# A change to a kernel

A Trainium2 kernel in raw Bass for eight cores. Each change is traced through the code before it is run; then its result is given, and at the end why.

## The inputs

From the reference program:

~~~python
kernel_name = 'mk_audio_tower_d1_tok_aud1d768_r4_ddd79c'
~~~

The reference program's inputs, by name, type and shape, before any split over the cores:

~~~text
x: float32 [8, 120000]
L0_tok_conv_w0: float32 [128, 1, 10]
L0_tok_ln_g0: float32 [128]
L0_tok_ln_b0: float32 [128]
L0_tok_conv_w1: float32 [128, 128, 3]
L0_tok_ln_g1: float32 [128]
L0_tok_ln_b1: float32 [128]
L0_tok_conv_w2: float32 [128, 128, 3]
L0_tok_ln_g2: float32 [128]
L0_tok_ln_b2: float32 [128]
L0_tok_conv_w3: float32 [128, 128, 3]
L0_tok_ln_g3: float32 [128]
L0_tok_ln_b3: float32 [128]
L0_tok_conv_w4: float32 [128, 128, 3]
L0_tok_ln_g4: float32 [128]
L0_tok_ln_b4: float32 [128]
L0_tok_conv_w5: float32 [128, 128, 2]
L0_tok_ln_g5: float32 [128]
L0_tok_ln_b5: float32 [128]
L0_tok_conv_w6: float32 [128, 128, 2]
L0_tok_ln_g6: float32 [128]
L0_tok_ln_b6: float32 [128]
L0_tok_fln_g: float32 [128]
L0_tok_fln_b: float32 [128]
L0_tok_proj_w: float32 [128, 192]
L0_tok_proj_b: float32 [192]
L0_attn_w_qkv: float32 [576, 192]
L0_attn_w_proj: float32 [192, 192]
L0_attn_b_proj: float32 [192]
L0_ffn_gate_weight: float32 [8, 192]
L0_ffn_gate_bias: float32 [8]
L0_ffn_w1: float32 [8, 128, 192]
L0_ffn_w2: float32 [8, 192, 128]
L0_ffn_w3: float32 [8, 128, 192]
L0_ffn_sw1: float32 [128, 192]
L0_ffn_sw2: float32 [192, 128]
L0_ffn_sw3: float32 [128, 192]
~~~

## The kernel

This version passes the check below. Parts that the changes do not touch are left out, as marked.

~~~python
import math
from contextlib import ExitStack
import numpy as np
import concourse.bass as bass
from concourse import mybir
f32 = mybir.dt.float32
f16 = mybir.dt.float16
bf16 = mybir.dt.bfloat16
i32 = mybir.dt.int32
ACT = mybir.ActivationFunctionType
ALU = mybir.AluOpType
AX = mybir.AxisListType
CH = 128
BATCH, POS_ALL = 8, 374
CORES = 8
POS = -(-POS_ALL // CORES)
POS_PAD = POS + 1
SAMPLES = 320
X_ALL = 120000
TAPS = [10, 3, 3, 3, 3, 2, 2]
STEP0 = 4096
LAYER_COLS = [STEP0 >> l for l in range(6)]
STEPS = BATCH * POS_PAD * 64 // STEP0
BN = 6
EPS_SUM = CH * 1e-5
ROOT_CH = math.sqrt(CH)
QUAD, HALF = 4, 2
COLS = 512
XROWS = HALF * TAPS[0] * QUAD
SROWS = 3 * TAPS[0] * QUAD
X_LEN = STEP0 * (STEPS + 2) + 8
FRONT_SIZES = {"mask": XROWS, "chunk_sum": 8, "w0": CH, "w0_rows": QUAD * CH, "take_high": 1}
FRONT_COLS = sum(FRONT_SIZES.values())
FRONT_ENDS = np.cumsum(list(FRONT_SIZES.values())).tolist()
FRONT = {name: slice(end - size, end) for (name, size), end in zip(FRONT_SIZES.items(), FRONT_ENDS)}
# ... lines 36 to 38 left out
G0, G1, G2, G3 = range(4)
FIRST = {G0: 1, G1: 1, G2: 1, G3: 2}
LAST = {G0: STEPS, G1: STEPS, G2: STEPS, G3: STEPS + 3}
UNITS = [("L0", 6), ("L0", 7), (G2, 0), (G2, 1), ("L0", 0), ("L0", 1), (G0, 0), ("L0", 2), (G0, 1), ("L0", 3),
         (G1, 0), ("L0", 4), (G1, 1), ("L0", 5), (G3, 0), (G3, 1)]
BEHIND = [1] * 4 + [0] * 12
UNIT = {kind: u for u, kind in enumerate(UNITS)}
BANK = [0, 1, 2, 0, 1, 2, 0, 1, 2, 0, 1, 2, 0, 1, 2, 1]
STAGE = [u % 4 for u in range(16)]
VECTOR_CASTS = [[], [UNIT[G2, 1]], [], [], [UNIT[G3, 0]]]
VECTOR_HIGH = [u for place in VECTOR_CASTS for u in place]
TILES = {G0: [(1, t) for t in range(8)], G1: [(1, t) for t in range(8, 16)],
         G2: [(2, t) for t in range(8)],
         G3: [(3, t) for t in range(4)] + [(4, 0), (4, 1), (5, 0)]}
YPAIR = {G0: 0, G1: 1, G3: 0, G2: 1}
SPLIT_STEPS = {STEPS + 1: [0, 1, 2, 3, 4], STEPS + 2: [5, 6]}
JOIN_STEP, JOIN_GROUPS, JOIN_AT = 2, (G0, G1), (2,)
FILL = {"layer 3 gelu": 8, "layer 4 norm": 6, "layer 4 gelu": 6, "layer 5 norm": 6, "layer 5 gelu": 6,
        "layer 6 norm": 10, "layer 6 gelu": 2, "last norm": 12, "experts norm": 8, "experts input": 4}
GRAM_OPS, GRAM_FROM = 7, 3
# ... lines 59 to 64 stand in the diff
    return 0 if kind == "L0" else FIRST[kind]
def last_step(kind):
    return STEPS - 1 if kind == "L0" else LAST[kind]
def active(kind, s):
    return first_step(kind) <= s <= last_step(kind)
def layer_active(layer, s):
    return layer not in TAIL_STEPS or TAIL_STEPS[layer][0] <= s <= TAIL_STEPS[layer][1]
def tiles_of(g, s):
    return [(n, layer, t) for n, (layer, t) in enumerate(TILES[g]) if active(g, s) and layer_active(layer, s)]
def half_tiles(g, s, b):
    return [n for n, _, _ in tiles_of(g, s) if n // 4 == b]
def unit_active(u, s):
    kind, b = UNITS[u]
    return active(kind, s) if kind == "L0" else bool(half_tiles(kind, s, b))
def half_order(s):
    return (1, 0) if s > STEPS else (0, 1)
# ... lines 81 to 84 left out
def step_count(g, s):
    return sum(x <= s for x, _ in halves(g))
def halo_made(layer, n):
    kind = HALO_UNIT[layer][0]
    return all(active(kind, s) and layer_active(layer, s) for s in (n - 1, n))
# ... lines 90 to 93 left out
def units_at(n):
    units = [u for u in range(16) if unit_active(u, n - BEHIND[u])]
    return units if n <= STEPS else sorted(units, key=lambda u: (UNITS[u] == (G3, 0), u))
ORDER = [(u, n - BEHIND[u]) for n in range(STEPS + 4) for u in units_at(n)]
def vector_high(u, s):
    return u in VECTOR_HIGH or s > STEPS or (UNITS[u], s) == ((G2, 0), STEPS)
def high_count(u, s):
    return sum(vector_high(*x) == vector_high(u, s) for x in ORDER[:in_order(u, s)])
POOL_UNITS = sum(len(units_at(n)) for n in range(STEPS + 1))
# ... lines 103 to 107 left out
def conv_tower(nc, d, keep):
    lasting, gain_s, WH, WL, H5, M, bias, ones, wt, loads, splits = keep
    ident, gains = lasting[:, 0:128], lasting[:, 128:144]
    ctx = ExitStack()
    with ctx:
        def sb(name, shape, dt=f32):
            return ctx.enter_context(nc.sbuf_tensor(name, shape, dt))
        def ps(name, shape):
            return ctx.enter_context(nc.psum_tensor(name, shape, f32))
        def sem(name):
            return ctx.enter_context(nc.semaphore(name))
        front = sb("front_constants", [128, FRONT_COLS])
        mask = front[0:XROWS, FRONT["mask"]]
        chunk_sum = front[0:XROWS, FRONT["chunk_sum"]]
        w0 = front[0:TAPS[0], FRONT["w0"]]
        w0_rows = front[0:SROWS, FRONT["w0_rows"]].rearrange("p (q c) -> p q c", q=QUAD)
        take_high = front[0:SROWS, FRONT["take_high"]]
        W = sb("conv_w", [128, 16, CH])
        Wsum = sb("conv_w_sum", [128, 16])
        w0sum = sb("w0_sum", [TAPS[0], 1])
        w0c = sb("w0_centred", [TAPS[0], CH])
        row_sum = sb("w0_rows_sum", [SROWS, QUAD])
        row_high = sb("w0_rows_high", [SROWS, QUAD, CH], f16)
        w0_low = sb("w0_rows_low", [SROWS // 3, QUAD, CH], f16)
# ... lines 132 to 138 stand in the diff
        raw = [sb(f"raw_{n}", list(hi.shape)) for n, (_, hi, _) in enumerate(splits)]
        S = sb("windows_stacked", [SROWS, HALF, COLS], f16)
        H = [sb(f"act{l}", [128, 2, LAYER_COLS[l] + 2], f16) for l in range(5)]
        H.append(H5)
        probe = sb("gelu_table_probe", [1, 2])
        p_mean = sb("proj_mean", [128, 1])
# ... lines 145 to 151 left out
        zeros = sb("zeros", [128, 2, 1], f16)
        A = [sb(f"gelu{k}", [128, COLS]) for k in range(4)]
        T = [sb(f"scaled{k}", [128, 8, CH]) for k in range(2)]
        stats = sb("stats", [128, 4, BN])
        roots = {k: [sb(f"rsqrt_{k}_{n}", [128, w]) for n in range(3)] for k, w in (("g", 8), ("x", 32))}
        Y = [ps(f"Y{k}", [128, 8, CH]) for k in range(2)]
        E = [ps(f"E{k}", [128, COLS]) for k in range(3)]
        GB = ps("gram_bank", [128, COLS])
        def root_tiles(k, bank, at, width):
# ... lines 161 to 167 stand in the diff
        lasting_in = sem("lasting_in")
        weights_ready = sem("weights_ready")
        gains_ready = sem("gains_ready")
        w0_centred = sem("w0_centred")
        w0_turned = sem("w0_turned")
        w0_expanded = sem("w0_expanded")
# ... lines 174 to 180 stand in the diff
        proj_t = sem("proj_turned_done")
        proj_k = sem("proj_turns_kept")
        qkv_made = sem("proj_qkv_made")
        bias_cleared = sem("bias_buffers_cleared")
        bias_rounded = sem("bias_high_done")
        raw_in = sem("raw_in")
        mean_ready = sem("conv_w_mean_ready")
        row_mean = sem("w0_rows_mean_ready")
        first_weights = sem("layer_1_weights_ready")
# ... lines 190 to 194 left out
        w_centred = sem("conv_w_centred")
        w_high = sem("conv_w_high_done")
        z_ready = sem("z_ready")
        q_ready = sem("q_ready")
# ... lines 199 to 201 left out
        xn_done = sem("xn_done")
        xhl_done = sem("xhl_done")
        s_in = [sem(f"s_in{j}") for j in range(HALF)]
# ... lines 205 to 208 left out
        scaled = {g: sem(f"scaled{g}") for g in range(4)}
# ... lines 210 to 217 left out
        def every_target(u):
            kind, k = UNITS[u]
            if kind == "L0":
                return [(0, 1 + COLS * k, 0, COLS)]
            if kind == G0:
                return [(1, 1 + COLS * k, 0, COLS)]
            if kind == G1:
                return [(1, 1 + 1024 + COLS * k, 0, COLS)]
            if kind == G2:
                return [(2, 1 + COLS * k, 0, COLS)]
            if k == 0:
                return [(3, 1, 0, COLS)]
# ... lines 230 to 234 left out
        def high_half(eng, u, n):
            s = n - BEHIND[u]
            eng.wait_ge(gelu_done, in_order(u, s))
            kind, part = UNITS[u]
            reader, at = {"L0": (G0 if part < 4 else G1, s), G0: (G2, s - 1), G1: (G2, s - 1),
                          G2: (G3, s), G3: (G3, s)}[kind]
            if at >= FIRST[reader]:
                half = {G2: 0, G3: 1}.get(kind)
                eng.wait_ge(y_ready[reader], step_count(reader, at) if half is None else half_count(reader, at, half))
            for layer, last in enumerate(HALO_UNIT):
                if (kind, part) == last and halo_made(layer, s):
                    eng.wait_ge(halo[layer], halo_count(layer, s))
            for layer, col, c, cols in unit_target(u, s):
                dst, src = act_cols(layer, 0, col, cols, s), A[STAGE[u]][:, c:c + cols]
                if vector_high(u, s):
                    ins = nc.vector.tensor_copy(dst, src)
                else:
                    ins = nc.scalar.activation(dst, src, ACT.Copy)
            ins.then_inc(high_done[vector_high(u, s)], 1)
        join_turns = GB[:, 0:2 * 128 + 2]
        join_q = GB[:, 2 * 128 + 2:2 * 128 + 2 + D]
        join_bias_q = Y[1][:].rearrange("p t c -> p (t c)")[0:BROWS, 0:D]
        join_bias_kv = Y[1][:].rearrange("p t c -> p (t c)")[0:BROWS, COLS:COLS + 2 * D]
# ... lines 258 to 260 left out
        def wait_low(eng, u, s):
            n = in_order(u, s)
            if n > POOL_UNITS:
                eng.wait_ge(tail_low, n - POOL_UNITS)
            else:
                eng.wait_ge(low_done, n)
        def keep_halo(eng, layer, n, reader, count):
            if not halo_made(layer, n):
                return
            eng.wait_ge(y_ready[reader], count)
            wait_low(eng, UNIT[HALO_UNIT[layer]], n - 1)
            last = LAYER_COLS[layer]
            (nc.vector if n > STEPS else nc.gpsimd).tensor_tensor(
                H[layer][:, :, 0:1], H[layer][:, :, last:last + 1], zeros[:], ALU.add).then_inc(halo[layer], 1)
        def low_half(eng, u, n):
            s = n - BEHIND[u]
            eng.wait_ge(high_done[vector_high(u, s)], high_count(u, s))
            ops, done = (nc.vector, tail_low) if n > STEPS else (nc.gpsimd, low_done)
            for layer, col, c, cols in unit_target(u, s):
# ... lines 280 to 295 stand in the diff
                        sp.wait_ge(xhigh, g + 2)
                    if part == 1:
# ... lines 298 to 309 stand in the diff
                        sp.wait_ge(e_ready, in_order(UNIT["L0", 7], n - 1))
                    stack_windows(1, n - 1)
                if not active("L0", n):
# ... lines 313 to 319 stand in the diff
            later += [(dst, src, later_in) for dst, src in loads[JOIN_LOADS:]]
            share = -(-len(later) // STEPS)
            for n in range(STEPS + 1):
# ... lines 323 to 347 stand in the diff
                    last = nc.tensor.matmul(GB[:, n * 8:n * 8 + 8], Q[:, n * 128:n * 128 + 128], chunk_sum,
                                            start=True, stop=True)
                last.then_inc(v_ready, 1)
            def gram_r(g):
                pe.wait_ge(rx_ready, g + 2)
                for n in range(4):
                    last = nc.tensor.transpose(GB[0:XROWS, n * 128:n * 128 + 128], RX[:, n * XROWS:(n + 1) * XROWS],
# ... lines 355 to 362 stand in the diff
                begins = first == 0 if begins is None else begins
                if g == G0 and s == FIRST[G0] and begins:
                    pe.wait_ge(first_weights, 1)
                if g == G2 and s == FIRST[G2] and begins:
                    pe.wait_ge(weights_ready, 1)
                if begins:
                    before, at = {G0: (G3, s - 1), G1: (G2, s - 1), G3: (G0, s), G2: (G1, s)}[g]
                    if step_count(before, at):
                        pe.wait_ge(scaled[before], step_count(before, at))
                if g == G0 and first == 0 and halo_count(0, s - 1):
                    pe.wait_ge(halo[0], halo_count(0, s - 1))
                every = tiles_of(g, s)
                mine = [x for x in every if first <= x[0] < first + count]
                for n, layer, t in mine:
                    at = s if g == G2 else s - 1
                    v = {1: UNIT["L0", t // 2], 2: UNIT[(G0, G1)[t // 4 % 2], t // 2 % 2],
# ... lines 379 to 381 left out
                    taps = TAPS[layer]
                    w = 3 * (layer - 1)
                    src = H[layer - 1]
                    k = 0
                    for tap in range(taps):
                        c = 256 * t + tap
                        for part, wt_part in ((0, WH), (0, WL), (1, WH)):
                            last = nc.tensor.matmul(Y[YPAIR[g]][:, n, :], src[:, part, c:c + 255:2], wt_part[:, w + tap, :],
                                                    start=(k == 0), stop=(k == 3 * taps - 1))
# ... lines 391 to 397 left out
            def turn(g, b, n):
# ... lines 399 to 402 left out
                pe.wait_ge(scaled[g], half_count(g, s, b))
# ... lines 404 to 408 left out
            def layer0(c, n):
                u = UNIT["L0", c]
                s = n - BEHIND[u]
                if not active("L0", s):
                    return
                wait_bank(u, n)
                if s == 0 and c < QUAD:
                    rows = slice(0, SROWS // 3)
                    pe.wait_ge(xhigh, 1)
                    nc.tensor.matmul(E[BANK[u]][:], W0P[rows, c, :], XHL[rows, 0, :], start=True, stop=False)
                    nc.tensor.matmul(E[BANK[u]][:], w0_low[:, c, :], XHL[rows, 0, :], start=False, stop=False)
                    pe.wait_ge(xhl_done, 1)
                    nc.tensor.matmul(E[BANK[u]][:], W0P[rows, c, :], XHL[rows, 1, :], start=False, stop=True).then_inc(e_ready, 1)
# ... lines 422 to 477 left out
            for n in range(STEPS + 1):
                step(n)
            def turn_projection():
                pe.wait_ge(proj_c, 2)
                pe.wait_ge(xhl_done, STEPS + 1)
                pe.wait_ge(scaled[G2], step_count(G2, STEPS))
# ... lines 484 to 490 left out
            def keep_busy(count):
                for _ in range(count):
                    nc.tensor.matmul(Y[0][:, 0:4, :].rearrange("p t c -> p (t c)"), WH[:, 0, :], WH[:, 0:COLS // CH, :].rearrange("p t c -> p (t c)"), start=True, stop=True)
            n = STEPS + 1
# ... lines 495 to 499 left out
            with_qkv(join_q, PT1, PT2, slice(0, D))
            conv(G3, n, 0, 4)
            with_qkv(join_bias_q, PB1, PB2, slice(0, D))
            turn(G3, 1, n)
            with_qkv(join_bias_kv, PB1, PB2, slice(D, 3 * D))
            with_qkv(join_kv, PT1, PT2, slice(D, 3 * D))
            turn(G3, 0, n)
            keep_busy(FILL["layer 3 gelu"])
            n = STEPS + 2
# ... lines 509 to 512 left out
            n = STEPS + 3
# ... lines 514 to 517 left out
        def rsqrt_ops(tiles, source, n, at=0):
            x, xy, a, y0, xs, y1 = (t[:, at:at + n] for t in tiles)
            v = nc.vector
            yield lambda: v.tensor_scalar(x, source, 0.0, EPS_SUM, ALU.max, ALU.add)
            yield lambda: v.tensor_scalar(y0.bitcast(i32), x.bitcast(i32), -0.5, MAGIC, ALU.mult, ALU.add)
            yield lambda: v.tensor_tensor(xy, x, y0, ALU.mult)
            yield lambda: (v.scalar_tensor_tensor(a, xy, NEWTON1[0], y0, ALU.mult, ALU.mult),
                           v.tensor_tensor(xs, x, y0, ALU.mult))[-1]
            yield lambda: (v.scalar_tensor_tensor(y0, a, NEWTON1[1], y0, ALU.add, ALU.mult),
                           v.scalar_tensor_tensor(xy, a, NEWTON1[1], xs, ALU.add, ALU.mult))[-1]
            yield lambda: v.scalar_tensor_tensor(a, xy, NEWTON2[0], y0, ALU.mult, ALU.mult)
            yield lambda: v.scalar_tensor_tensor(y1, a, NEWTON2[1], y0, ALU.add, ALU.mult)
        @block.vector
        def _(dve):
            done = [0]
            def chained(ins):
# ... lines 534 to 545 stand in the diff
                GB[:, 0:TAPS[0]].unsqueeze(1).unsqueeze(3).to_broadcast([128, HALF, TAPS[0], QUAD]),
# ... lines 547 to 555 stand in the diff
                for n, op in enumerate(rsqrt_ops(gram_root, GB[:, 0:32], 32)):
                    if n:
                        dve.wait_ge(gram_link, base + n)
                    yield op().then_inc(gram_link, 1)
                dve.wait_ge(gram_link, base + GRAM_OPS)
                r = gram_root[5].rearrange("p (a q) -> p a q", q=QUAD).unsqueeze(2)
                nc.vector.tensor_copy(RX[:].rearrange("p (a k q) -> p a k q", k=TAPS[0], q=QUAD),
                                      r.to_broadcast([128, 4 * HALF, TAPS[0], QUAD])).then_inc(rx_ready, 1)
            def gram_rsqrt(g):
                for _ in gram_rsqrt_ops(g):
                    pass
            def gram_scale(g):
                dve.wait_ge(r_ready, g + 2)
                if g == 0:
                    dve.wait_ge(e_ready, in_order(UNIT["L0", QUAD - 1], 0))
                for j in range(HALF):
# ... lines 572 to 578 stand in the diff
                nc.vector.tensor_tensor(XHL[:, 1, :], scaled_windows, XHL[:, 0, :], ALU.subtract).then_inc(xhl_done, 1)
            every_square = stats[:].rearrange("p a (t x) -> p (a t) x", x=3)[:, :, 2]
            norm_links = {g: [0] for g in range(4)}
            def statistics(g, s, places, links, count):
                y = Y[YPAIR[g]]
                for p in sorted({n // 2 for n in places}):
                    if 2 * p + 1 in places:
                        pair = y[:, 2 * p:2 * p + 2, :].rearrange("p t c -> p c t")
                    else:
                        pair = y[:, 2 * p, :].unsqueeze(2).to_broadcast([128, CH, 2])
# ... lines 589 to 592 left out
            def scale(g, s, b):
# ... lines 594 to 596 left out
                before, at = {G0: (G3, s - 1), G3: (G0, s), G1: (G2, s - 1), G2: (G1, s)}[g]
# ... lines 598 to 601 left out
                p = slice(places[0], places[-1] + 1)
                nc.vector.tensor_tensor(T[YPAIR[g]][:, p, :], Y[YPAIR[g]][:, p, :],
                                        group_root[g][5][:, p].unsqueeze(2).to_broadcast([128, len(places), CH]),
                                        ALU.mult).then_inc(scaled[g], 1)
# ... lines 606 to 608 left out
            def norm(g, s, and_gram=False, begun=False):
# ... lines 610 to 614 left out
                gram = gram_rsqrt_ops(s) if and_gram else iter(())
                for n, op in enumerate(rsqrt_ops(group_root[g], every_square, 8)):
                    norm_links[g][0] += 1
                    op().then_inc(link[g], 1)
                    if n >= GRAM_FROM:
                        next(gram, None)
# ... lines 621 to 623 left out
                for b in range(2):
                    scale(g, s, b)
                    next(gram, None)
                for _ in gram:
# ... lines 628 to 631 left out
                for op in rsqrt_ops(group_root[g], every_square[:, 4 * b:4 * b + 4], 4, 4 * b):
                    made[0] += 1
                    op().then_inc(links, 1)
                    yield
                    dve.wait_ge(links, made[0])
            def cast(place, n):
# ... lines 638 to 664 stand in the diff
                cast(2, n)
                if active("L0", n):
                    gram_q(n)
                if active(G3, n):
                    norm(G3, n, active("L0", n))
                elif active("L0", n):
                    gram_rsqrt(n)
                cast(3, n)
                if active("L0", n):
                    gram_scale(n)
                if active(G2, n) and n < STEPS:
                    first_statistics(G2, n)
                cast(4, n)
            def centre_projection():
                dve.wait_ge(join_in, 16 * JOIN_LOADS)
                for w, mean, centred in ((wt["proj"], p_mean, Pc), (wt["proj_b"], pb_mean, pbc)):
                    chained(nc.vector.reduce_sum(mean[:], w[:], AX.X))
                    yield
                    chained(nc.vector.tensor_scalar(mean[:], mean[:], -1.0 / D, None, ALU.mult))
                    yield
                    nc.vector.tensor_tensor(centred[:], w[:], mean[:].to_broadcast(list(w.shape)), ALU.add).then_inc(proj_c, 1)
                    yield
                out_bias, low = slice(3 * D, 5 * D), slice(32, BROWS)
                chained(nc.vector.tensor_copy(bias[:, out_bias], wt["out_bias"][:]))
                yield
                nc.vector.tensor_tensor(bias[low, out_bias], wt["out_bias"][low, :], bias[low, out_bias], ALU.subtract)
            join = centre_projection()
            for n in range(STEPS + 1):
                step(n)
            def finish(u, n, between=iter(())):
                if UNITS[u] == (G3, 0):
                    keep_halo(dve, 3, n, G3, half_count(G3, n, 1))
                if UNITS[u] == (G3, 1):
# ... lines 698 to 703 left out
            n = STEPS + 1
            for _ in join:
                pass
            other_links = [0]
            first = norm_half_ops(G2, n - 1, 0, link[G2], norm_links[G2])
            second = norm_half_ops(G2, n - 1, 1, tail_link, other_links)
            for _ in first:
                next(second)
            scale(G2, n - 1, 0)
            for _ in second:
# ... lines 714 to 716 left out
            for _ in range(EARLY_OPS):
# ... lines 718 to 720 left out
            for _ in early:
                pass
            scale(G3, n, 1)
            for _ in norm_half_ops(G3, n, 0, link[G3], norm_links[G3]):
# ... lines 725 to 728 left out
            low = slice(32, BROWS)
            dve.wait_ge(bias_rounded, 2)
            for cols, row in ((slice(D, 3 * D), join_bias_kv), (slice(0, D), join_bias_q)):
                nc.vector.tensor_tensor(bias[low, cols], row[low], bias[low, cols], ALU.subtract)
            norm(G3, n + 1)
            finish(UNIT[G3, 1], n + 1)
            norm(G3, n + 2)
# ... lines 736 to 741 stand in the diff
            nc.scalar.activation(row_high[:], w0_rows, ACT.Copy).then_inc(row_link, 1)
            act.wait_ge(w_centred, 1)
            nc.scalar.activation(WH[:, TAPS[1]:, :], W[:, TAPS[1]:, :], ACT.Copy).then_inc(w_high, 1)
            act.wait_ge(lasting_in, 16)
            nc.scalar.activation(gain_s[:], gains[:, 0:8], ACT.Copy, scale=ROOT_CH).then_inc(gains_ready, 1)
            act.wait_ge(gains_ready, 1)
            act.wait_ge(act_zero, 2)
            def gelu(u, n):
                s = n - BEHIND[u]
                act.wait_ge(e_ready, in_order(u, s))
                prev = previous_user(STAGE, u, n)
                if prev:
                    wait_low(act, prev[0], prev[1])
                for layer, _, c, cols in unit_target(u, s):
                    ins = nc.scalar.activation(A[STAGE[u]][:, c:c + cols], E[BANK[u]][:, c:c + cols], ACT.Gelu,
                                               scale=gain_s[:, layer:layer + 1], bias=gains[:, 8 + layer:9 + layer])
                ins.then_inc(gelu_done, 1)
            def step(n):
                for u in range(16):
                    if unit_active(u, n - BEHIND[u]):
                        gelu(u, n)
                    v, at = (u - 1, n) if u else (15, n - 1)
                    if v not in VECTOR_HIGH and unit_active(v, at - BEHIND[v]):
                        high_half(act, v, at)
            for n in range(STEPS + 1):
                step(n)
            high_half(act, 15, STEPS)
            def split(n):
                act.wait_ge(raw_in, 16 * sum(len(srcs) for srcs, _, _ in splits))
                for k in SPLIT_STEPS.get(n, []):
                    nc.scalar.activation(splits[k][1][:], raw[k][:], ACT.Copy).then_inc(split_high, 1)
            def keep_projection():
                act.wait_ge(proj_t, 1)
                act.wait_ge(bias_cleared, 3)
                for dst, src in ((PT1[:], join_turns[:, 0:128]), (PT2[:], join_turns[0:D2, 128:256]),
                                 (PB1[:, 0:BROWS:32], join_turns[:, 256:257].to_broadcast([128, 2])),
                                 (PB2[:, 0:BROWS:32], join_turns[0:D2, 257:258].to_broadcast([D2, 2]))):
                    nc.scalar.activation(dst, src, ACT.Copy).then_inc(proj_k, 1)
            for n in range(STEPS + 1, STEPS + 4):
                for u in units_at(n):
                    if UNITS[u] == (G3, 1):
                        if n == STEPS + 1:
# ... lines 784 to 788 left out
                if n == STEPS + 1:
                    act.wait_ge(qkv_made, 1)
                    nc.scalar.activation(M[:, 0:D], join_q, ACT.Copy)
                    act.wait_ge(qkv_made, 2)
                    nc.scalar.activation(bias[:, 0:D], join_bias_q, ACT.Copy).then_inc(bias_rounded, 1)
                    act.wait_ge(qkv_made, 3)
                    nc.scalar.activation(bias[:, D:3 * D], join_bias_kv, ACT.Copy).then_inc(bias_rounded, 1)
                    act.wait_ge(qkv_made, 4)
                    nc.scalar.activation(M[:, D:3 * D], join_kv, ACT.Copy)
        @block.gpsimd
        def _(pool):
# ... lines 800 to 802 left out
            nc.gpsimd.memset(H5[:, :, (STEPS + 2) * 128:], 0.0)
# ... lines 804 to 807 left out
            pool.wait_ge(row_mean, 1)
            nc.gpsimd.tensor_tensor(w0_rows, w0_rows, row_sum[:].unsqueeze(2).to_broadcast([SROWS, QUAD, CH]), ALU.add)\
# ... lines 810 to 812 left out
            third = slice(0, SROWS // 3)
            nc.gpsimd.tensor_tensor(w0_low[:], w0_rows[third], row_high[third], ALU.subtract)\
                .then_inc(row_link, 1)
            pool.wait_ge(row_link, 3)
            nc.gpsimd.tensor_tensor(row_high[:], row_high[:], take_high.unsqueeze(2).to_broadcast([SROWS, QUAD, CH]),
                                    ALU.mult).then_inc(row_link, 1)
            pool.wait_ge(row_link, 4)
            nc.gpsimd.tensor_tensor(W0P[:], w0_rows, row_high[:], ALU.add).then_inc(w0_stacked, 1)
            rest = slice(TAPS[1], 16)
            pool.wait_ge(mean_ready, 1)
            nc.gpsimd.tensor_tensor(W[:, rest, :], W[:, rest, :], Wsum[:, rest].unsqueeze(2).to_broadcast([128, 16 - TAPS[1], CH]),
                                    ALU.add).then_inc(w_centred, 1)
            pool.wait_ge(w_high, 1)
            nc.gpsimd.tensor_tensor(WL[:, rest, :], W[:, rest, :], WH[:, rest, :], ALU.subtract).then_inc(weights_ready, 1)
            def step(n):
                for u in units_at(n):
                    kind = UNITS[u]
                    if kind == ("L0", 0):
                        keep_halo(pool, 0, n, G0, step_count(G0, n))
                    if kind == (G0, 0):
                        keep_halo(pool, 1, n, G2, step_count(G2, n - 1))
                    if kind == (G3, 0):
                        keep_halo(pool, 2, n, G3, step_count(G3, n))
                        keep_halo(pool, 3, n, G3, step_count(G3, n))
                    if kind == (G3, 1):
                        keep_halo(pool, 4, n, G3, step_count(G3, n))
                    low_half(pool, u, n)
            for n in range(STEPS + 1):
                step(n)
            for n in sorted(SPLIT_STEPS):
                for k in SPLIT_STEPS[n]:
                    _, hi, lo = splits[k]
                    p = lo.shape[0]
                    pool.wait_ge(split_high, k + 1)
                    nc.gpsimd.tensor_tensor(lo[:], raw[k][0:p], hi[0:p], ALU.subtract)
# ... lines 848 to 850 left out
GPOS = POS_PAD // GROUPS
# ... lines 852 to 854 left out
HEADS, HD = 12, 16
SLOT = 32
CHUNK = 128 // SLOT
CHUNKS = HEADS // CHUNK
VSLOT = 4 * HD
# ... lines 860 to 886 left out
def tokens_part(nc, keep, wt, out, S, link, out_left):
    lasting, gain_s, WH, WL, H5, M, bias, ones = keep
    ident, gains = lasting[:, 0:128], lasting[:, 128:144]
    ctx = ExitStack()
    with ctx:
        def sb(name, shape, dt=f32):
            return ctx.enter_context(nc.sbuf_tensor(name, shape, dt))
        B = [ctx.enter_context(nc.psum_tensor(f"bank{k}", [128, COLS], f32)) for k in range(8)]
# ... lines 895 to 907 left out
        VN = [sb(f"values_normed_halves{k}", [TOK, GROUPS, HEADS, VSLOT], f16) for k in range(2)]
        ident16 = sb("ident_f16", [128, 128], f16)
        Q = sb("queries", [GPOS, GROUPS, HEADS, SLOT])
# ... lines 911 to 948 left out
        def wait_high(eng, n):
            eng.wait_ge(S["ex"], n + 1)
            eng.wait_ge(S["p_high_a" if n in SCALAR_HIGH else "p_high"], sum((u in SCALAR_HIGH) == (n in SCALAR_HIGH) for u in range(n + 1)))
# ... lines 952 to 960 left out
        def wait_hidden_low(eng, n):
            if n in VECTOR_UL:
                eng.wait_ge(S["hid_low_v"], VECTOR_UL.index(n) + 1)
            else:
                eng.wait_ge(S["hid_low"], n + 1)
# ... lines 966 to 968 left out
        def _(pe):
# ... lines 970 to 972 left out
            def turn(src, bank, width, sem_):
# ... lines 974 to 1030 left out
            def query_scores(bank, chunks):
                rows = 64 * len(chunks)
# ... lines 1033 to 1054 left out
            def vv_scores(n):
                g, half, third = UNITS_VV[n]
                bank = VV_BANKS[n % len(VV_BANKS)]
                rows = slice(VSLOT * half, VSLOT * (half + 1))
# ... lines 1059 to 1170 left out
        def _(act):
            A = nc.scalar.activation
# ... lines 1173 to 1180 left out
            for bank, some in ((3, slice(0, 2)), (2, slice(2, 3))):
# ... lines 1182 to 1184 left out
                A(raw[:, some, :], o, ACT.Copy).then_inc(S["v_raw"], 1)
# ... lines 1186 to 1196 left out
            A(KT[0][:], B[0][:, 0:NTOK], ACT.Copy).then_inc(S["kt_s"], 1)
            act.wait_ge(S["vn_f"], 1)
            A(VN[0][:].rearrange("p g h d -> p (g h) d")[:, :, HD:2 * HD], vn[:], ACT.Copy).then_inc(S["vn_h"], 1)
            for c in range(1, CHUNKS):
                act.wait_ge(S["kt"], c + 1)
                A(KT[c][:], B[c][:, 0:NTOK], ACT.Copy).then_inc(S["kt_s"], 1)
# ... lines 1203 to 1206 left out
            for k, p in VT_SCALAR:
                act.wait_ge(S["vt"], 3 * k + p + 1)
                A(VT[k][:, 2 * p:2 * p + 2, :], turned_values(k, p), ACT.Copy).then_inc(S["vt_s"], 1)
            for n in range(len(UNITS_VV)):
# ... lines 1211 to 1218 left out
                for k, rows in enumerate((128, 64)):
                    if n == QX_AT[k]:
                        act.wait_ge(S["s0in"], k + 1)
                        A(S0[0:rows, k, :], S0[0:rows, k, :], ACT.Exp, scale=0.25).then_inc(S["ex0"], 1)
                if n == QW_AT:
                    for g in range(GROUPS):
                        act.wait_ge(S["p0t"], max(g + 1, 2))
                        A(P[0][:, g, :, 0:GPOS], query_weights_turned(g), ACT.Copy).then_inc(S["p0_high"], 1)
            A(tiny[:, 1:2], tiny[:, 0:1], ACT.Sigmoid)
            for g in range(GROUPS):
                act.wait_ge(S["ot"], 2 * (g + 1))
                A(XT1[:, g_cols(g)], B[MIXED_BANKS[g]][:, 0:TOK], ACT.Copy).then_inc(S["ot_s"], 1)
                A(XT2[:, g_cols(g)], B[MIXED_BANKS[g]][0:D2, TOK:2 * TOK], ACT.Copy).then_inc(S["ot_s"], 1)
            for n, some in enumerate((slice(0, 2), slice(2, 3))):
                cols, wide = slice(some.start * TOK, some.stop * TOK), slice(0, (some.stop - some.start) * TOK)
                act.wait_ge(S["yt"], 2 * some.stop)
                A(YH[:, cols], B[NORMED_BANKS[n][0]][:, wide], ACT.Copy).then_inc(S["yh"], 1)
                A(YS[0:D2, cols], B[NORMED_BANKS[n][1]][0:D2, wide], ACT.Copy).then_inc(S["yh"], 1)
            act.wait_ge(S["xn"], GROUPS)
            for n, some in enumerate((slice(0, 2), slice(2, 3))):
                A(h0[:, some, :], B[KEPT[n]][:, 0:(some.stop - some.start) * D].rearrange("p (g d) -> p g d", d=D), ACT.Copy).then_inc(S["h0"], 1)
# ... lines 1240 to 1247 left out
        def _(dve):
            v = nc.vector
            count = [0]
            def chained(ins):
                count[0] += 1
                ins.then_inc(link, 1)
                dve.wait_ge(link, count[0])
# ... lines 1255 to 1281 left out
            v.tensor_tensor(TA[:], B[0][:, 0:NTOK].rearrange("p (g c) -> p g c", g=GROUPS),
                            r[:, 0:GROUPS].unsqueeze(2).to_broadcast([TOK, GROUPS, CH]), ALU.mult).then_inc(S["t6"], 1)
# ... lines 1284 to 1308 left out
            v.tensor_tensor(vn[:], raw[:].rearrange("p g (h d) -> p (g h) d", h=HEADS),
                            r.unsqueeze(2).to_broadcast([TOK, GROUPS * HEADS, HD]), ALU.mult).then_inc(S["vn_f"], 1)
            dve.wait_ge(S["vn_f"], 1)
            first, second = (VN[k][:].rearrange("p g h d -> p (g h) d") for k in range(2))
            high, low = first[:, :, 0:HD], first[:, :, 2 * HD:3 * HD]
            chained(v.tensor_copy(high, vn[:]))
            v.tensor_tensor(low, vn[:], high, ALU.subtract).then_inc(S["vn"], 1)
# ... lines 1316 to 1330 left out
            def query_weights_low(g):
                dve.wait_ge(S["p0_high"], max(g + 1, 2))
                v.tensor_tensor(P[1][:, g, :, 0:GPOS], query_weights_turned(g), P[0][:, g, :, 0:GPOS], ALU.subtract).then_inc(S["p0_low"], 1)
            def query_softmax(k):
                rows = (128, 64)[k]
# ... lines 1336 to 1341 left out
            def mixed_over_sum(g):
# ... lines 1343 to 1345 left out
                v.tensor_tensor(O[:, g, :].rearrange("p (h d) -> p h d", h=HEADS), mixed[:, :, 0:HD],
                                RZ[:, g, :].unsqueeze(2).to_broadcast([TOK, HEADS, HD]), ALU.mult).then_inc(S["o"], 1)
# ... lines 1348 to 1359 left out
            def normed_low(n, some):
                cols, wide = slice(some.start * TOK, some.stop * TOK), slice(0, (some.stop - some.start) * TOK)
                dve.wait_ge(S["yh"], 2 * n + 1)
                v.tensor_tensor(YL[:, cols], B[NORMED_BANKS[n][0]][:, wide], YH[:, cols], ALU.subtract).then_inc(S["yl"], 1)
                dve.wait_ge(S["yh"], 2 * n + 2)
                v.tensor_tensor(YS[D2:128, cols], B[NORMED_BANKS[n][1]][0:D2, wide], YS[0:D2, cols], ALU.subtract).then_inc(S["yl"], 1)
# ... lines 1366 to 1370 left out
            for g in range(GROUPS):
                v.tensor_scalar(xn[:, g, :], pair(KEPT, g), halves[:, g, 1:2], r[:, g:g + 1], ALU.subtract, ALU.mult).then_inc(S["xn"], 1)
            normed_low(0, slice(0, 2))
            normed_low(1, slice(2, 3))
            def gated(n):
# ... lines 1376 to 1379 left out
                v.tensor_tensor(U[n % 2][:], sl[n % 2][:], B[2 + n % 2][:, 0:NTOK], ALU.mult).then_inc(S["gated"], 1)
                dve.wait_ge(S["gated"], n + 1)
                v.tensor_copy(UH[:, n, :], U[n % 2][:]).then_inc(S["hid_high"], 1)
                if n in VECTOR_UL:
                    dve.wait_ge(S["hid_high"], n + 1)
                    v.tensor_tensor(UL[:, n, :], U[n % 2][:], UH[:, n, :], ALU.subtract).then_inc(S["hid_low_v"], 1)
# ... lines 1386 to 1432 left out
        def _(pool):
            nc.gpsimd.memset(K[:], 0.0).then_inc(S["padded"], 1)
            nc.gpsimd.memset(V[:], 1.0).then_inc(S["padded"], 1)
            nc.gpsimd.memset(Q[:], 0.0).then_inc(S["padded"], 1)
            pool.wait_ge(S["tiny"], 1)
            for k in range(2):
                nc.gpsimd.tensor_tensor(VN[k][:].rearrange("p g h d -> p (g h) d")[:, :, 3 * HD:],
                                        wt["near_v"][:, k * GPOS:(k + 1) * GPOS].unsqueeze(1).to_broadcast([TOK, GROUPS * HEADS, GPOS]),
                                        no_bias[:].unsqueeze(1).to_broadcast([TOK, GROUPS * HEADS, GPOS]), ALU.add).then_inc(S["mask"], 1)
# ... lines 1442 to 1453 left out
            nc.gpsimd.tensor_tensor(halves_v[:, 1, :], flat, halves_v[:, 0, :], ALU.subtract).then_inc(S["v_split"], 1)
# ... lines 1455 to 1458 left out
            for n in range(NFE):
# ... lines 1460 to 1462 left out
                nc.gpsimd.tensor_tensor(UL[:, n, :], U[n % 2][:], UH[:, n, :], ALU.subtract).then_inc(S["hid_low"], 1)
        @block.sync
        def _(sp):
            for n, gs_ in enumerate((slice(0, 2), slice(2, 3))):
                sp.wait_ge(S["acc"], GROUPS * (NFE - 1) + gs_.stop)
                sp.dma_start(out[gs_].rearrange("g p d -> p g d"), h0[:, gs_, :]).then_inc(out_left, 16)
            sp.wait_ge(out_left, 32)
JOIN_LOADS = 5
WEIGHTS = {
# ... lines 1472 to 1476 left out
def audio_tower(nc, d, out):
    ctx = ExitStack()
    with ctx:
        def sb(name, shape, dt=f32):
            return ctx.enter_context(nc.sbuf_tensor(name, shape, dt))
        S = {n: ctx.enter_context(nc.semaphore("s_" + n)) for n in TOKEN_SIGNALS}
        link = ctx.enter_context(nc.semaphore("token_link"))
# ... lines 1484 to 1486 left out
        WH = sb("conv_w_high", [128, 16, CH], f16)
        WL = sb("conv_w_low", [128, 16, CH], f16)
        M = sb("proj_qkv", [128, 3 * D])
# ... lines 1490 to 1493 left out
        src = {
# ... lines 1495 to 1499 left out
        loads = [(wt[n][:], src[n]) for n in WEIGHTS]
# ... lines 1501 to 1511 left out
def layout(inputs):
# ... lines 1513 to 1516 left out
    x5 = []
# ... lines 1518 to 1527 left out
    rows = np.arange(XROWS)
    chunk = rows // 40 * 4 + rows % 4
    front = np.zeros((128, FRONT_COLS), np.float32)
# ... lines 1531 to 1533 left out
    w0_rows = np.zeros((3, TAPS[0], QUAD, QUAD, CH), np.float32)
# ... lines 1535 to 1576 left out
~~~

## The check

Each version is built for the chip and then run in the instruction-level simulator with its race detector on. The run must end, and the outputs must be finite and agree with the reference within bounds. A version can fail by a data race, a semaphore race, a deadlock, NaN or inf, wrong values, a read of memory that it has not written, or a refusal by the build. The simulator fills memory that was never written with NaN and refuses most reads of bytes that still belong to an earlier tile.

## Change 1, to the kernel above

~~~diff
--- before.py
+++ after.py
@@ -59,6 +59,7 @@
 GROUP_ROOT_AT = 480
 G1_LINKS = 2 + GRAM_OPS
 EARLY_OPS = 2
+START_FILL = {"loads": 7, "expanded": 1, "masked": 2, "products": 3, "roots": 10, "scaled": 5}
 TAIL_STEPS = {3: (2, STEPS + 1), 4: (3, STEPS + 2), 5: (4, STEPS + 3)}
 HALO_UNIT = [("L0", 7), (G1, 1), (G2, 1), (G3, 0), (G3, 1)]
 def first_step(kind):
@@ -132,7 +133,8 @@
         w0x = sb("w0_expanded", [128, XROWS])
         gram = sb("gram", [XROWS, XROWS])
         W0P = sb("w0_stacked", [SROWS, QUAD, CH], f16)
-        X = sb("windows", [XROWS, COLS])
+        X = [sb(f"windows{k}", [XROWS, COLS]) for k in range(2)]
+        idle = sb("idle_work", [128, COLS], f16)
         Q = sb("window_products", [XROWS, COLS])
         RX = sb("window_scales", [128, 4 * XROWS])
         XHL = sb("windows_high_low", [XROWS, 2, COLS], f16)
@@ -161,7 +163,7 @@
             return [bank[:, at + n * width:at + (n + 1) * width] for n in range(3)] + [t[:] for t in roots[k]]
         spare = Y[0][:].rearrange("p t c -> p (t c)")
         group_root = {g: root_tiles("g", *((spare, 7 * CH) if g == G3 else (GB, GROUP_ROOT_AT)), 8) for g in range(4)}
-        gram_root = root_tiles("x", GB, 32, 32)
+        gram_root = root_tiles("x", GB, 32, 32)[:5] + [GB[:, 128:160]]
         consts_in = sem("consts_in")
         w1_in = sem("layer_1_w_in")
         w_in = sem("w_in")
@@ -174,7 +176,9 @@
         w0_stacked = sem("w0_stacked")
         act_zero = sem("act_zero")
         setup = sem("setup_link")
-        x_in = sem("x_in")
+        x_in = [sem(f"x_in{k}") for k in range(2)]
+        idle_ready = sem("idle_work_cleared")
+        rows_in = sem("w0_rows_in")
         later_in = sem("later_in")
         join_in = sem("join_weights_in")
         proj_c = sem("proj_centred_done")
@@ -280,16 +284,23 @@
                 ins = ops.tensor_tensor(act_cols(layer, 1, col, cols, s), A[STAGE[u]][:, c:c + cols],
                                         act_cols(layer, 0, col, cols, s), ALU.subtract)
             ins.then_inc(done, 1)
+        def load_windows_on(eng, g):
+            k = (g + 1) % 2
+            for j in range(HALF):
+                for k5 in range(2):
+                    p = j * 40 + k5 * 20
+                    start = (g + 1) * STEP0 + j * 2048 + k5
+                    src = d["x5"][:, start:start + 2048]
+                    eng.dma_start(X[k][p:p + 20, :], src.rearrange("k (q n) -> k q n", q=QUAD)).then_inc(x_in[k], 16)
+        def x_loaded(g):
+            return 64 * ((g + 1) // 2 + 1)
         @block.sync
         def _(sp):
-            sp.dma_start(front[:], d["front"]).then_inc(consts_in, 16)
+            small = slice(0, FRONT["w0"].stop)
+            rows = slice(FRONT["w0_rows"].start, FRONT_COLS)
+            sp.dma_start(front[:, small], d["front"][:, small]).then_inc(consts_in, 16)
             def load_windows(g):
-                for j in range(HALF):
-                    for k5 in range(2):
-                        p = j * 40 + k5 * 20
-                        start = (g + 1) * STEP0 + j * 2048 + k5
-                        src = d["x5"][:, start:start + 2048]
-                        sp.dma_start(X[p:p + 20, :], src.rearrange("k (q n) -> k q n", q=QUAD)).then_inc(x_in, 16)
+                load_windows_on(sp, g)
             def stack_windows(j, g):
                 for part, row in ((0, 0), (0, 80), (1, 40)):
                     if row == 0:
@@ -298,12 +309,11 @@
                         sp.wait_ge(xhl_done, g + 2)
                     sp.dma_start(S[row:row + 40, j, :], XHL[j * 40:j * 40 + 40, part, :]).then_inc(s_in[j], 16)
             sp.dma_start(lasting[:], d["lasting"]).then_inc(lasting_in, 16)
-            load_windows(-1)
+            sp.dma_start(front[:, rows], d["front"][:, rows]).then_inc(rows_in, 16)
             taps = TAPS[1]
             sp.dma_start(W[:, 0:taps, :], d["wconv"][:, 0:taps, :]).then_inc(w1_in, 16)
+            load_windows(0)
             sp.dma_start(W[:, taps:, :], d["wconv"][:, taps:, :]).then_inc(w_in, 16)
-            sp.wait_ge(xn_done, 1)
-            load_windows(0)
             def step(n):
                 if n <= STEPS:
                     if n >= 1:
@@ -313,7 +323,7 @@
                     return
                 sp.wait_ge(e_ready, in_order(UNIT["L0", 3], n))
                 stack_windows(0, n)
-                sp.wait_ge(xn_done, n + 2)
+                sp.wait_ge(xn_done, n + 1)
                 load_windows(n + 1)
             later = [(dst, src, join_in) for dst, src in loads[:JOIN_LOADS]]
             later += [(w[row:row + src.shape[0]], src, raw_in) for w, (srcs, _, _) in zip(raw, splits) for row, src in srcs]
@@ -323,25 +333,33 @@
                 step(n)
                 for dst, src, done in later[n * share:(n + 1) * share]:
                     sp.dma_start(dst, src).then_inc(done, 16)
-            sp.wait_ge(x_in, 64 * (STEPS + 2))
+            for g in (STEPS - 1, STEPS):
+                sp.wait_ge(x_in[(g + 1) % 2], x_loaded(g))
             for j in range(HALF):
                 sp.wait_ge(s_in[j], stacked(j, STEPS - 1))
             sp.wait_ge(later_in, 16 * (len(loads) - JOIN_LOADS))
         @block.tensor
         def _(pe):
+            def start_busy(name):
+                for _ in range(START_FILL[name]):
+                    nc.tensor.matmul(Y[0][:, 0:4, :].rearrange("p t c -> p (t c)"), idle[:, 0:128], idle[:], start=True, stop=True)
+            pe.wait_ge(idle_ready, 1)
+            start_busy("loads")
             pe.wait_ge(lasting_in, 16)
             pe.wait_ge(w0_centred, 1)
             nc.tensor.transpose(GB[:, 0:TAPS[0]], w0c[:], ident[0:TAPS[0], 0:TAPS[0]]).then_inc(w0_turned, 1)
+            start_busy("expanded")
             pe.wait_ge(w0_expanded, 1)
             nc.tensor.matmul(GB[0:XROWS, 0:XROWS], w0x[:], w0x[:], start=True, stop=True).then_inc(w0_turned, 1)
+            start_busy("masked")
             pe.wait_ge(w0_expanded, 2)
             def gram_z(g):
-                pe.wait_ge(x_in, 64 * (g + 2))
+                pe.wait_ge(x_in[(g + 1) % 2], x_loaded(g))
                 if g >= 0:
                     pe.wait_ge(xhl_done, g + 1)
                 if active(G1, g):
                     pe.wait_ge(link[G1], G1_LINKS * g)
-                nc.tensor.matmul(GB[0:XROWS, :], gram[:], X[:], start=True, stop=True).then_inc(z_ready, 1)
+                nc.tensor.matmul(GB[0:XROWS, :], gram[:], X[(g + 1) % 2][:], start=True, stop=True).then_inc(z_ready, 1)
             def gram_v(g):
                 pe.wait_ge(q_ready, g + 2)
                 for n in range(4):
@@ -355,8 +373,11 @@
                                                ident[:])
                 last.then_inc(r_ready, 1)
             gram_z(-1)
+            start_busy("products")
             gram_v(-1)
+            start_busy("roots")
             gram_r(-1)
+            start_busy("scaled")
             pe.wait_ge(w0_stacked, 1)
             pe.wait_ge(act_zero, 2)
             def conv(g, s, first=0, count=8, begins=None):
@@ -534,12 +555,11 @@
                 done[0] += 1
                 ins.then_inc(setup, 1)
                 dve.wait_ge(setup, done[0])
+            nc.vector.memset(idle[:], 0.0).then_inc(idle_ready, 1)
             dve.wait_ge(consts_in, 16)
             chained(nc.vector.reduce_sum(w0sum[:], w0, AX.X))
             chained(nc.vector.tensor_scalar(w0sum[:], w0sum[:], -1.0 / CH, None, ALU.mult))
             nc.vector.tensor_tensor(w0c[:], w0, w0sum[:].to_broadcast([TAPS[0], CH]), ALU.add).then_inc(w0_centred, 1)
-            chained(nc.vector.reduce_sum(row_sum[:], w0_rows, AX.X))
-            nc.vector.tensor_scalar(row_sum[:], row_sum[:], -1.0 / CH, None, ALU.mult).then_inc(row_mean, 1)
             dve.wait_ge(w0_turned, 1)
             nc.vector.tensor_copy(
                 w0x[:].rearrange("p (j k q) -> p j k q", j=HALF, q=QUAD),
@@ -547,9 +567,12 @@
             ).then_inc(w0_expanded, 1)
             dve.wait_ge(w0_turned, 2)
             nc.vector.tensor_tensor(gram[:], GB[0:XROWS, 0:XROWS], mask, ALU.mult).then_inc(w0_expanded, 1)
+            dve.wait_ge(rows_in, 16)
+            chained(nc.vector.reduce_sum(row_sum[:], w0_rows, AX.X))
+            nc.vector.tensor_scalar(row_sum[:], row_sum[:], -1.0 / CH, None, ALU.mult).then_inc(row_mean, 1)
             def gram_q(g):
                 dve.wait_ge(z_ready, g + 2)
-                nc.vector.tensor_tensor(Q[:], GB[0:XROWS, :], X[:], ALU.mult).then_inc(q_ready, 1)
+                nc.vector.tensor_tensor(Q[:], GB[0:XROWS, :], X[(g + 1) % 2][:], ALU.mult).then_inc(q_ready, 1)
             def gram_rsqrt_ops(g):
                 dve.wait_ge(v_ready, g + 2)
                 base = GRAM_OPS * (g + 1)
@@ -572,7 +595,7 @@
                     if g >= 0 and stacked(j, g - 1):
                         dve.wait_ge(s_in[j], stacked(j, g - 1))
                 scaled_windows = GB[0:XROWS, :]
-                nc.vector.tensor_tensor(scaled_windows, scaled_windows, X[:], ALU.mult).then_inc(xn_done, 1)
+                nc.vector.tensor_tensor(scaled_windows, scaled_windows, X[(g + 1) % 2][:], ALU.mult).then_inc(xn_done, 1)
                 dve.wait_ge(xn_done, g + 2)
                 nc.vector.tensor_copy(XHL[:, 0, :], scaled_windows).then_inc(xhigh, 1)
                 dve.wait_ge(xhigh, g + 2)
@@ -638,27 +661,31 @@
                 for u in VECTOR_CASTS[place]:
                     if unit_active(u, n - BEHIND[u]):
                         high_half(dve, u, n)
-            gram_q(-1)
+            def centre_mean(taps):
+                chained(nc.vector.reduce_sum(Wsum[:, taps], W[:, taps, :], AX.X))
+                return nc.vector.tensor_scalar(Wsum[:, taps], Wsum[:, taps], -1.0 / CH, None, ALU.mult)
+            def split_first(taps):
+                chained(nc.vector.tensor_tensor(W[:, taps, :], W[:, taps, :],
+                                                Wsum[:, taps].unsqueeze(2).to_broadcast([128, taps.stop - taps.start, CH]), ALU.add))
+                chained(nc.vector.tensor_copy(WH[:, taps, :], W[:, taps, :]))
+                nc.vector.tensor_tensor(WL[:, taps, :], W[:, taps, :], WH[:, taps, :], ALU.subtract).then_inc(first_weights, 1)
             first = slice(0, TAPS[1])
             rest = slice(TAPS[1], 16)
-            dve.wait_ge(w_in, 16)
-            chained(nc.vector.reduce_sum(Wsum[:, rest], W[:, rest, :], AX.X))
-            nc.vector.tensor_scalar(Wsum[:, rest], Wsum[:, rest], -1.0 / CH, None, ALU.mult).then_inc(mean_ready, 1)
+            gram_q(-1)
+            dve.wait_ge(w1_in, 16)
+            chained(centre_mean(first))
             gram_rsqrt(-1)
             gram_scale(-1)
-            dve.wait_ge(w1_in, 16)
-            chained(nc.vector.reduce_sum(Wsum[:, first], W[:, first, :], AX.X))
-            chained(nc.vector.tensor_scalar(Wsum[:, first], Wsum[:, first], -1.0 / CH, None, ALU.mult))
-            chained(nc.vector.tensor_tensor(W[:, first, :], W[:, first, :],
-                                            Wsum[:, first].unsqueeze(2).to_broadcast([128, TAPS[1], CH]), ALU.add))
-            chained(nc.vector.tensor_copy(WH[:, first, :], W[:, first, :]))
-            nc.vector.tensor_tensor(WL[:, first, :], W[:, first, :], WH[:, first, :], ALU.subtract).then_inc(first_weights, 1)
+            split_first(first)
             def step(n):
                 if active(G2, n - 1):
                     norm(G2, n - 1, begun=True)
                 cast(0, n)
                 if active(G0, n):
                     norm(G0, n)
+                if n == 1:
+                    dve.wait_ge(w_in, 16)
+                    centre_mean(rest).then_inc(mean_ready, 1)
                 cast(1, n)
                 if active(G1, n):
                     norm(G1, n)
@@ -736,6 +763,7 @@
             finish(UNIT[G3, 1], n + 2)
         @block.scalar
         def _(act):
+            load_windows_on(act, -1)
             act.wait_ge(probe_zero, 1)
             nc.scalar.activation(probe[:, 1:2], probe[:, 0:1], ACT.Gelu)
             act.wait_ge(row_link, 1)
~~~

### Trace

1. Hunks, in diff order.
- `START_FILL`: fill counts.
- `X` becomes two buffers `[XROWS, COLS]`, and `idle` is new (f16, 128×512).
- `gram_root[5]` moves from SBUF to `GB[:, 128:160]`.
- `x_in` becomes two semaphores; `idle_ready` and `rows_in` are new.
- `load_windows_on` and `x_loaded` are new. The front load is split, and the window load of g=-1 leaves the sync queue.
- Sync's step waits `xn_done` n+1 instead of n+2; the end waits change.
- PE: `start_busy` matmuls into `Y[0]`; `gram_z` picks X by parity.
- DVE: idle memset first; the `w0_rows` mean comes later, after `rows_in`; parity in `gram_q` and `gram_scale`.
- DVE: the `first` mean moves earlier and `split_first` follows `gram_scale(-1)`. The `rest` mean, with its `mean_ready`, moves into `step(1)`.
- Scalar: `load_windows_on(act, -1)` goes first.

2. Split front load. The order is mask, chunk_sum, w0, w0_rows, take_high, so `small` covers the first three. DVE reads `w0` after `consts_in` 16. `mask` and `chunk_sum` are read later, behind that wait through `w0_centred`. `w0_rows` is read by DVE after `rows_in` 16. Pool is behind `row_mean`, and scalar behind `row_link` 1, which is chained to it. `take_high` is used at `row_link` 3. Every reader is covered.

3. X double buffer. g=-1 goes to X[0], g=0 to X[1], g=1 to X[0]. `x_loaded(-1)`=64, `x_loaded(0)`=64, `x_loaded(1)`=128. At n=0 sync waits `xn_done` 1 (g=-1 scaled), then loads g=1 into X[0]. The last X[0] reader for g=-1 is that scaling; `gram_z` and `gram_q` precede it by the z/q/v/r chain. In the middle, n=3 waits 4 (g=2 scaled, buffer 1) and loads g=4 into buffer 1. On one semaphore the next batch is issued only after the previous batch was awaited, so counts do not mix. At the end both parities are awaited. That closes with `sp.wait_ge(xn_done, n + 1)`.

4. `gram_root[5]` in PSUM. The last Newton op reads `a` (PSUM) and `y0` (SBUF) and writes `y1` to PSUM in fp32: one tensor input from PSUM, legal. Columns 128:160 lie clear of 0:128 (v, x, xy, a) and of 480 onward. The copy to `RX` waits `gram_link` base+7. PE overwrites GB only after `rx_ready`. No conflict.

5. Idle matmuls. `idle` is zeroed by DVE with `idle_ready`, and PE waits 1. The output is one 512-column bank of `Y[0]`, which no printed engine touches before the first conv. PE writes complete in program order. Closed.

6. `first` weights. `centre_mean(first)` follows `w1_in` 16 and is chained. `split_first` chains each stage and then increments `first_weights`, which conv G0 awaits. Closed.

7. `mean_ready`: who waits for it? Before the change it was incremented in DVE's setup, before `gram_rsqrt(-1)`. Now it comes at n=1, after `norm(G0, 1)`. Pool waits `pool.wait_ge(mean_ready, 1)` before `w_centred`, and later `w_high`, all ahead of its step loop. Scalar, unchanged by the diff, executes `act.wait_ge(w_centred, 1)` and then the `WH[:, TAPS[1]:, :]` copy before `gelu` is even defined and run. The scalar hunk only adds the DMA at the top. So no gelu, scalar high half or pool low half can run until DVE gets to the middle of step 1.

8. Can DVE reach that point without scalar and pool? DVE step 0: G0, G1, G2, G3 are inactive (FIRST is 1 or 2), and the casts are of (G2,1) and (G3,0), inactive. `gram_q(0)` and `gram_rsqrt(0)` need only PE. Then `gram_scale(0)` runs `dve.wait_ge(e_ready, in_order(UNIT["L0", QUAD - 1], 0))`, so PE must have completed layer0 for chunks 0..3 at n=0. Active units at n=0 are u4 (bank 1), u5 (bank 2), u7 (bank 1), u9 (bank 0), u11 (bank 2), u13 (bank 1). Chunk 2 (u7) needs the same bank 1 as chunk 0 (u4). `layer0` calls `wait_bank(u, n)` first. Its body is left out, but bank 1 may be rewritten only once u4's gelu has read it, and that gelu is scalar's. Scalar stands at `w_centred`.

9. Does the verdict hang only on the unseen `wait_bank`? Suppose PE passed it. DVE step 1 then runs `norm(G0, 1)` before the `if n == 1` block. It needs conv G0 at s=1, whose stationary data are `H[0]` high and low parts of step 0. The high parts come from scalar's `high_half` (L0 units are not in `VECTOR_HIGH`) after `gelu_done`; the low parts come from pool's `low_half`. Neither queue has entered its step loop. The wait lines of conv and norm are left out, but a correct conv cannot run earlier. A `wait_bank` without the gelu dependency would overwrite unread PSUM in the passing version, so a bank wait on gelu is the consistent reading.

10. The cycle: scalar waits `w_centred`; pool waits `mean_ready`; DVE waits `e_ready` for chunk 3 in `gram_scale(0)`; PE waits at chunk 2 for u4's gelu; scalar has not issued it. No other engine increments `mean_ready` or `w_centred` in the printed code. In the old order `mean_ready` came right after `w_in`, with no dependence on gelu, so the cycle is new.

11. Remaining places. `w_in` is loaded by sync without an obstacle. `load_windows_on(act, -1)` has no precondition and is a plain copy on an HWDGE queue. The sync end waits would pass if the steps ran. SBUF grows by about 3 KiB per partition; the total cannot be formed.

12. Weighing. Data placement, counts and operands close. The moved `mean_ready` closes a cycle on every schedule, because each engine's queue is in order and the blocked waits come first. The forecast is a hang in step 0, before any output is written. The residual doubt is only in the unprinted wait helpers.

Verdict before the run: it deadlocks (chance of passing: 3 in 100).

### Result

The version deadlocked.

~~~text
DeadlockException: Deadlock detected!
simulate(): machine quiescent with 28 timeline(s) still parked — deadlock:
  core 0 I-258: parked on SemWait { wait: SyncWait { sync_type: semaphore, id: 225, ant_name: Some("gelu_done"), wait_mode: sem_ge_imm, wait_value: Some(1), wait_reg: None }, receive_overhead_ns: 12 }
  core 0 I-2619: parked on SemWait { wait: SyncWait { sync_type: semaphore, id: 201, ant_name: Some("z_ready"), wait_mode: sem_ge_imm, wait_value: Some(2), wait_reg: None }, receive_overhead_ns: 7 }
  core 0 I-3635: parked on SemWait { wait: SyncWait { sync_type: semaphore, id: 199, ant_name: Some("conv_w_centred"), wait_mode: sem_ge_imm, wait_value: Some(1), wait_reg: None }, receive_overhead_ns: 8 }
[cut]
~~~

## Trying a fix

Steps 7 to 10 found it. In the cut message, `conv_w_centred` 1 is scalar's wait and `gelu_done` 1 likely PE's in `wait_bank`; `z_ready` 2 puts DVE at `gram_q(0)`, before step 8's place. `mean_ready` must precede step 0; after `split_first` the window scaling stays first.

~~~diff
--- before.py
+++ after.py
@@ -678,4 +678,6 @@
             gram_scale(-1)
             split_first(first)
+            dve.wait_ge(w_in, 16)
+            centre_mean(rest).then_inc(mean_ready, 1)
             def step(n):
                 if active(G2, n - 1):
@@ -684,7 +686,4 @@
                 if active(G0, n):
                     norm(G0, n)
-                if n == 1:
-                    dve.wait_ge(w_in, 16)
-                    centre_mean(rest).then_inc(mean_ready, 1)
                 cast(1, n)
                 if active(G1, n):
~~~

DVE reaches `mean_ready` with only sync's `w_in` load and the g=-1 windows behind it, none of which needs a gelu. Pool can then raise `w_centred` and scalar can enter its steps. `mean_ready` is still raised once, and `chained` keeps its count in queue order. No memory is added. The remaining risk is a fault in the two window buffers, the PSUM root tile or the idle matmuls that the deadlock hid; their printed waits appear to close. Chance of passing: 88 in 100.

The patched version passed the check.

The run confirms that raising `mean_ready` before DVE's `step(0)` ends the deadlock; it was not run on a chip. The patch cures the fault but gives up the mean's place in step 1, so the first gelu still stands behind `w_in`. "`mean_ready` must precede step 0" is stricter than the cycle asks: with the consumers where they are, the increment has to precede `gram_q(0)`, where DVE stopped. "only sync's `w_in` load and the g=-1 windows" omits `consts_in`, `rows_in` and `w1_in`, and `lasting_in`, which PE awaits before the transpose that DVE needs. The `wait_bank` reading is a guess.

## Why change 1 failed

The rule comes from the code: an in-order queue must not wait for a count that needs its own later work. Before the change, DVE raised `mean_ready` in its setup, behind loads and setup work alone. That place protected the waits which Pool and scalar keep ahead of their step loops. A chip would hang by the same waits (not run).

The trace in hindsight. The forecast of a deadlock was right. Steps 7 and 8 decided it: the late `mean_ready`, the waits ahead of both step loops, and the reuse of bank 1 by u4 and u7.

Step 10 is false in "DVE waits `e_ready` for chunk 3 in `gram_scale(0)`". The message shows that DVE stops earlier, in `gram_q(0)`; `gram_z(0)` had not run. Step 8 assumed the same position when it passed over `gram_q(0)` as needing "only PE".

Steps 8 and 10 rested on the left-out body of `wait_bank`. The parked wait for the first gelu likely settles that doubt. The order of `gram_z(0)` and chunk 2 on PE is also left out. No second fault was named, and the patched version showed none.

To carry over. When a semaphore increment moves from setup into a later loop step, list every queue that waits for it before its own loop, and check whether reaching the new increment needs work which those queues issue after that wait.
